# Attention and encoder-row rework: constant softmax term taken out of the products, encoder projection broadcast through DRAM

A Trainium2 kernel in Tile, reviewed for correctness before it was run.

## The reference

~~~python
import numpy as np
import jax
import jax.numpy as jnp
def _softmax(x, axis=-1):
    return jax.nn.softmax(x, axis=axis)
def _gelu(x):
    return jax.nn.gelu(x, approximate=True)
def _silu(x):
    return jax.nn.silu(x)
def _sigmoid(x):
    return jax.nn.sigmoid(x)
def _layernorm(x, axis=-1, eps=1e-05):
    m = jnp.mean(x, axis=axis, keepdims=True)
    v = jnp.var(x, axis=axis, keepdims=True)
    return (x - m) / jnp.sqrt(v + eps)
def _scatter_add(tgt, idx, src, axis=0):
    return tgt.at[idx].add(src)
def _segment_sum(src, seg, n):
    return jax.ops.segment_sum(src, seg, n)
kernel_name = 'mk_decoder_preln_d1_seqx_r4_c02fbc'
def setup_inputs(seed: int=0):
    np.random.seed(seed)
    _w = jnp.asarray
    def _rec_inputs():
        import jax
        import jax.numpy as jnp
        _rk = jax.random.key(seed)
        x = -0.0003929 + 0.9999 * jax.random.normal(jax.random.fold_in(_rk, 1), (16, 256, 256), jnp.float32)
        _lenS = 256 - jax.random.randint(jax.random.fold_in(_rk, 7), (16,), 0, max(1, 256 // 4) + 1, jnp.int32)
        _lenS2 = 256 - jax.random.randint(jax.random.fold_in(_rk, 8), (16,), 0, max(1, 256 // 4) + 1, jnp.int32)
        _ctx_1024P = jax.random.normal(jax.random.fold_in(_rk, 11), (16, 16, 256), jnp.float32)
        _ctx_1024c = jax.random.dirichlet(jax.random.fold_in(_rk, 511), 0.3 * jnp.ones((16,), jnp.float32), (16, 256))
        _ctx_1024t = jnp.einsum('bsk,bkd->bsd', _ctx_1024c, _ctx_1024P)
        _ctx_1024t = _ctx_1024t * jax.lax.rsqrt(jnp.mean(jnp.square(_ctx_1024t)) + 1e-12) * 0.953939
        ctx_1024 = -1.52775e-05 + 0.999936 * (_ctx_1024t + 0.3 * jax.random.normal(jax.random.fold_in(_rk, 611), (16, 256, 256), jnp.float32))
        return (x, ctx_1024)
    x, ctx_1024 = _rec_inputs()
    def _L0_attn_setup():
        import jax, jax.numpy as jnp
        import numpy as np
        DIMS = 256
        HEAD = 16
        HD = DIMS // HEAD
        EPS = 1e-05
        def _freqs_base():
            hd2 = HD // 2
            top = 2595.0 * jnp.log10(jnp.asarray(1.0 + 4000.0 / 200.0, dtype=jnp.float32))
            mel = jnp.power(10.0, jnp.linspace(0.0, top, hd2, dtype=jnp.float32) / 2595.0) - 1.0
            return 200.0 * mel / 1000.0
        def _rope(x, theta):
            T = x.shape[2]
            freqs = theta / 220.0 * _freqs_base()
            ang = jnp.arange(T, dtype=jnp.float32)[:, None] * freqs
            cos, sin = (jnp.cos(ang), jnp.sin(ang))
            xr = x.reshape(*x.shape[:-1], HD // 2, 2)
            a, b = (xr[..., 0], xr[..., 1])
            rot = jnp.stack([a * cos - b * sin, a * sin + b * cos], axis=-1)
            return rot.reshape(x.shape).astype(x.dtype)
        def _taylor_softmax(x):
            t = 1.0 + x + 0.5 * x * x
            return t / jnp.sum(t, axis=-1, keepdims=True)
        key = jax.random.key(seed)
        ks = jax.random.split(key, 4)
        B, T = (1, 512)
        s = 1.0 / np.sqrt(DIMS)
        return {'x': jax.random.normal(ks[0], (B, T, DIMS), dtype=jnp.float32), 'ln_w': jnp.ones((DIMS,), dtype=jnp.float32), 'ln_b': jnp.zeros((DIMS,), dtype=jnp.float32), 'w_q': jax.random.normal(ks[1], (DIMS, DIMS), dtype=jnp.float32) * s, 'w_kv': jax.random.normal(ks[2], (DIMS, 2 * DIMS), dtype=jnp.float32) * s, 'w_o': jax.random.normal(ks[3], (DIMS, DIMS), dtype=jnp.float32) * s, 'theta': jnp.asarray(10000.0, dtype=jnp.float32)}
    _L0_attn_all = _L0_attn_setup()
    _L0_attn_in = {k: v for k, v in _L0_attn_all.items() if k in ('ln_w', 'ln_b', 'w_q', 'w_kv', 'w_o', 'theta')}
    del _L0_attn_all
    def _L0_xattn_setup():
        import jax, jax.numpy as jnp
        import numpy as np
        DIM = 256
        key = jax.random.key(seed)
        k1, k2, k3, k4 = jax.random.split(key, 4)
        decoder_states = jax.random.normal(k1, (32, 128, DIM), dtype=jnp.float32)
        encoder_states = jax.random.normal(k2, (32, 256, DIM), dtype=jnp.float32)
        bound = 1.0 / np.sqrt(2 * DIM)
        mlp_weight = jax.random.uniform(k3, (1, 2 * DIM), minval=-bound, maxval=bound, dtype=jnp.float32)
        mlp_bias = jax.random.uniform(k4, (1,), minval=-bound, maxval=bound, dtype=jnp.float32)
        return {'decoder_states': decoder_states, 'encoder_states': encoder_states, 'step': 0, 'mlp_weight': mlp_weight, 'mlp_bias': mlp_bias}
    _L0_xattn_all = _L0_xattn_setup()
    _L0_xattn_in = {k: v for k, v in _L0_xattn_all.items() if k in ('mlp_weight', 'mlp_bias')}
    del _L0_xattn_all
    def _L0_ffn_setup():
        import jax, jax.numpy as jnp
        import numpy as np
        H = 256
        M = 128
        E = 16
        TOP_K = 2
        SCALE = 2.5
        NORM_TOPK = True
        B, S = (1, 256)
        def _moe(x, gate_w, w_gate, w_up, w_down, ws_gate, ws_up, ws_down):
            T = x.shape[0]
            shared = jax.nn.silu(x @ ws_gate) * (x @ ws_up) @ ws_down
            scores = jax.nn.sigmoid(x.astype(jnp.float32) @ gate_w.T.astype(jnp.float32))
            topk_w, topk_idx = jax.lax.top_k(scores, TOP_K)
            if NORM_TOPK and TOP_K > 1:
                topk_w = topk_w / (topk_w.sum(-1, keepdims=True) + 1e-20)
            topk_w = topk_w * SCALE
            route = jnp.zeros((T, E), topk_w.dtype).at[jnp.arange(T)[:, None], topk_idx].set(topk_w)
            g = jnp.einsum('th,ehm->etm', x, w_gate)
            u = jnp.einsum('th,ehm->etm', x, w_up)
            eo = jnp.einsum('etm,emh->eth', jax.nn.silu(g) * u, w_down)
            routed = jnp.einsum('te,eth->th', route.astype(x.dtype), eo)
            return routed + shared
        key = jax.random.key(seed)
        ks = jax.random.split(key, 8)
        std = 0.02
        return {'hidden_states': jax.random.normal(ks[0], (B, S, H), jnp.float32), 'gate_w': jax.random.normal(ks[1], (E, H), jnp.float32) * std, 'w_gate': jax.random.normal(ks[2], (E, H, M), jnp.float32) * std, 'w_up': jax.random.normal(ks[3], (E, H, M), jnp.float32) * std, 'w_down': jax.random.normal(ks[4], (E, M, H), jnp.float32) * std, 'ws_gate': jax.random.normal(ks[5], (H, M), jnp.float32) * std, 'ws_up': jax.random.normal(ks[6], (H, M), jnp.float32) * std, 'ws_down': jax.random.normal(ks[7], (M, H), jnp.float32) * std}
    _L0_ffn_all = _L0_ffn_setup()
    _L0_ffn_in = {k: v for k, v in _L0_ffn_all.items() if k in ('gate_w', 'w_gate', 'w_up', 'w_down', 'ws_gate', 'ws_up', 'ws_down')}
    del _L0_ffn_all
    return {'x': x, 'ctx_1024': ctx_1024, 'L0_attn_ln_w': _L0_attn_in['ln_w'], 'L0_attn_ln_b': _L0_attn_in['ln_b'], 'L0_attn_w_q': _L0_attn_in['w_q'], 'L0_attn_w_kv': _L0_attn_in['w_kv'], 'L0_attn_w_o': _L0_attn_in['w_o'], 'L0_attn_theta': _L0_attn_in['theta'], 'L0_xattn_mlp_weight': _L0_xattn_in['mlp_weight'], 'L0_xattn_mlp_bias': _L0_xattn_in['mlp_bias'], 'L0_ffn_gate_w': _L0_ffn_in['gate_w'], 'L0_ffn_w_gate': _L0_ffn_in['w_gate'], 'L0_ffn_w_up': _L0_ffn_in['w_up'], 'L0_ffn_w_down': _L0_ffn_in['w_down'], 'L0_ffn_ws_gate': _L0_ffn_in['ws_gate'], 'L0_ffn_ws_up': _L0_ffn_in['ws_up'], 'L0_ffn_ws_down': _L0_ffn_in['ws_down']}
def reference(x, ctx_1024, L0_attn_ln_w, L0_attn_ln_b, L0_attn_w_q, L0_attn_w_kv, L0_attn_w_o, L0_attn_theta, L0_xattn_mlp_weight, L0_xattn_mlp_bias, L0_ffn_gate_w, L0_ffn_w_gate, L0_ffn_w_up, L0_ffn_w_down, L0_ffn_ws_gate, L0_ffn_ws_up, L0_ffn_ws_down):
    import jax
    import jax.numpy as jnp
    def _L0_attn_ref(x, ln_w, ln_b, w_q, w_kv, w_o, theta):
        import jax, jax.numpy as jnp
        import numpy as np
        DIMS = 256
        HEAD = 16
        HD = DIMS // HEAD
        EPS = 1e-05
        def _freqs_base():
            hd2 = HD // 2
            top = 2595.0 * jnp.log10(jnp.asarray(1.0 + 4000.0 / 200.0, dtype=jnp.float32))
            mel = jnp.power(10.0, jnp.linspace(0.0, top, hd2, dtype=jnp.float32) / 2595.0) - 1.0
            return 200.0 * mel / 1000.0
        def _rope(x, theta):
            T = x.shape[2]
            freqs = theta / 220.0 * _freqs_base()
            ang = jnp.arange(T, dtype=jnp.float32)[:, None] * freqs
            cos, sin = (jnp.cos(ang), jnp.sin(ang))
            xr = x.reshape(*x.shape[:-1], HD // 2, 2)
            a, b = (xr[..., 0], xr[..., 1])
            rot = jnp.stack([a * cos - b * sin, a * sin + b * cos], axis=-1)
            return rot.reshape(x.shape).astype(x.dtype)
        def _taylor_softmax(x):
            t = 1.0 + x + 0.5 * x * x
            return t / jnp.sum(t, axis=-1, keepdims=True)
        B, T, _ = x.shape
        mu = jnp.mean(x, axis=-1, keepdims=True)
        var = jnp.mean(jnp.square(x - mu), axis=-1, keepdims=True)
        h = (x - mu) * jax.lax.rsqrt(var + EPS) * ln_w + ln_b
        q = h @ w_q
        kv = h @ w_kv
        k, v = (kv[..., :DIMS], kv[..., DIMS:])
        def to_heads(t):
            return t.reshape(B, T, HEAD, HD).transpose(0, 2, 1, 3)
        q, k, v = (to_heads(q), to_heads(k), to_heads(v))
        scale = HD ** (-0.5)
        q = _rope(q, theta)
        k = _rope(k, theta)
        qk = jnp.einsum('bhkd,bhqd->bhkq', q, k) * scale
        attn = _taylor_softmax(qk)
        wv = jnp.einsum('bhkq,bhqd->bhkd', attn, v)
        wv = wv.transpose(0, 2, 1, 3).reshape(B, T, DIMS)
        return wv @ w_o
    def _L0_xattn_ref(decoder_states, encoder_states, step, mlp_weight, mlp_bias):
        import jax, jax.numpy as jnp
        import numpy as np
        DIM = 256
        w = mlp_weight[0]
        w_enc, w_dec = (w[:DIM], w[DIM:])
        enc_proj = encoder_states @ w_enc
        dec_proj = decoder_states @ w_dec
        attn = dec_proj[:, :, None] + enc_proj[:, None, :] + mlp_bias[0]
        return attn
    def _L0_ffn_ref(hidden_states, gate_w, w_gate, w_up, w_down, ws_gate, ws_up, ws_down):
        import jax, jax.numpy as jnp
        import numpy as np
        H = 256
        M = 128
        E = 16
        TOP_K = 2
        SCALE = 2.5
        NORM_TOPK = True
        B, S = (1, 256)
        def _moe(x, gate_w, w_gate, w_up, w_down, ws_gate, ws_up, ws_down):
            T = x.shape[0]
            shared = jax.nn.silu(x @ ws_gate) * (x @ ws_up) @ ws_down
            scores = jax.nn.sigmoid(x.astype(jnp.float32) @ gate_w.T.astype(jnp.float32))
            topk_w, topk_idx = jax.lax.top_k(scores, TOP_K)
            if NORM_TOPK and TOP_K > 1:
                topk_w = topk_w / (topk_w.sum(-1, keepdims=True) + 1e-20)
            topk_w = topk_w * SCALE
            route = jnp.zeros((T, E), topk_w.dtype).at[jnp.arange(T)[:, None], topk_idx].set(topk_w)
            g = jnp.einsum('th,ehm->etm', x, w_gate)
            u = jnp.einsum('th,ehm->etm', x, w_up)
            eo = jnp.einsum('etm,emh->eth', jax.nn.silu(g) * u, w_down)
            routed = jnp.einsum('te,eth->th', route.astype(x.dtype), eo)
            return routed + shared
        b, s, h = hidden_states.shape
        x = hidden_states.reshape(-1, h)
        out = _moe(x, gate_w, w_gate, w_up, w_down, ws_gate, ws_up, ws_down)
        return out.reshape(b, s, h)
    x = x + _L0_attn_ref(_layernorm(x, axis=-1), L0_attn_ln_w, L0_attn_ln_b, L0_attn_w_q, L0_attn_w_kv, L0_attn_w_o, L0_attn_theta)
    x = x + _L0_xattn_ref(_layernorm(x, axis=-1), ctx_1024, 0, L0_xattn_mlp_weight, L0_xattn_mlp_bias)
    x = x + _L0_ffn_ref(_layernorm(x, axis=-1), L0_ffn_gate_w, L0_ffn_w_gate, L0_ffn_w_up, L0_ffn_w_down, L0_ffn_ws_gate, L0_ffn_ws_up, L0_ffn_ws_down)
    return x
_drawn_inputs = setup_inputs
def setup_inputs(seed=0):
    import zlib
    import numpy as np
    out = dict(_drawn_inputs(seed))
    spreads = {'L0_attn_ln_w': (1.0, 0.6), 'L0_attn_ln_b': (0.0, 0.1)}
    factors = {'L0_ffn_gate_w': 3.358,
     'L0_ffn_w_gate': 3.144,
     'L0_ffn_w_up': 3.116,
     'L0_ffn_w_down': 3.112,
     'L0_ffn_ws_gate': 5.612,
     'L0_ffn_ws_up': 5.49,
     'L0_ffn_ws_down': 5.504}
    for name, (base, spread) in spreads.items():
        noise = np.random.default_rng([zlib.crc32(name.encode()), seed]).standard_normal(out[name].shape)
        drawn = base * np.exp(spread * noise) if base else spread * noise
        out[name] = jnp.asarray(drawn.astype(out[name].dtype))
    for name, factor in factors.items():
        out[name] = (out[name] * factor).astype(out[name].dtype)
    return out
~~~

## The kernel before

This version passed the check below.

~~~python
import math
from contextlib import ExitStack
import numpy as np
import concourse.bass as bass
import concourse.tile as tile
from concourse import mybir
from concourse._compat import with_exitstack
from concourse.bass import ds, ts
from concourse.masks import make_identity
F32 = mybir.dt.float32
AF = mybir.ActivationFunctionType
ALU = mybir.AluOpType
AX = mybir.AxisListType
PSUM = bass.MemoryType.PSUM
P = 128
EPS = 1e-5
HEADS, HD = 16, 16
TOP_SCALE = 2.5
FREQS_BASE = (
    0.0, 0.10897155106067657, 0.2773171067237854, 0.537386953830719,
    0.9391579627990723, 1.5598368644714355, 2.518697738647461, 4.000000953674316,
)
ROUND = 1.5 * 2.0**23
def two_pi_pieces():
    rest, pieces = 2 * math.pi, []
    for bits in (9, 21, 33):
        piece = math.floor(rest * 2.0**bits) / 2.0**bits
        pieces.append(piece)
        rest -= piece
    return pieces + [rest]
@with_exitstack
def decoder_kernel(
    ctx: ExitStack,
    tc: tile.TileContext,
    x: bass.AP,
    ctx_1024: bass.AP,
    ln_w: bass.AP,
    ln_b: bass.AP,
    w_q: bass.AP,
    w_kv: bass.AP,
    w_o: bass.AP,
    theta: bass.AP,
    mlp_weight: bass.AP,
    mlp_bias: bass.AP,
    gate_w: bass.AP,
    w_gate: bass.AP,
    w_up: bass.AP,
    w_down: bass.AP,
    ws_gate: bass.AP,
    ws_up: bass.AP,
    ws_down: bass.AP,
    out: bass.AP,
):
    nc = tc.nc
    B, T, D = x.shape
    E, _, M = w_gate.shape
    KT = D // P
    TT = T // P
    NT = B * TT
    H2 = 2 * HEADS
    GRP = HEADS // 4
    VW = 32
    HALF = HD // 2
    const = ctx.enter_context(tc.tile_pool(name="const", bufs=1))
    xin = ctx.enter_context(tc.tile_pool(name="xin", bufs=3))
    x_all = const.tile([P, NT, D], F32, name="x_all")
    loaded = {}
    def load(b):
        nc.sync.dma_start(out=x_all[:, ts(b, TT)], in_=x[b].rearrange("(t p) d -> p t d", p=P))
        ct = xin.tile([P, TT, D], F32, tag="c", name=f"c_{b}")
        nc.sync.dma_start(out=ct, in_=ctx_1024[b].rearrange("(t p) d -> p t d", p=P))
        loaded[b] = ct
    load(0)
    theta_bc = const.tile([P, 1], F32, name="theta_bc")
    nc.sync.dma_start(out=theta_bc, in_=theta.partition_broadcast(P))
    lnw_sb = const.tile([P, KT], F32, name="lnw_sb")
    lnb_sb = const.tile([P, KT], F32, name="lnb_sb")
    with nc.allow_non_contiguous_dma(reason="a feature to a partition, once"):
        nc.sync.dma_start(out=lnw_sb, in_=ln_w.rearrange("(k p) -> p k", p=P))
        nc.sync.dma_start(out=lnb_sb, in_=ln_b.rearrange("(k p) -> p k", p=P))
    wqkv = const.tile([P, KT, 3 * D], F32, name="wqkv")
    nc.sync.dma_start(out=wqkv[:, :, 0:D], in_=w_q.rearrange("(k p) f -> p k f", p=P))
    nc.sync.dma_start(out=wqkv[:, :, D : 3 * D], in_=w_kv.rearrange("(k p) f -> p k f", p=P))
    mlp_bc = const.tile([P, 2 * D], F32, name="mlp_bc")
    nc.sync.dma_start(out=mlp_bc, in_=mlp_weight[0].partition_broadcast(P))
    bias_bc = const.tile([P, 1], F32, name="bias_bc")
    nc.sync.dma_start(out=bias_bc, in_=mlp_bias.partition_broadcast(P))
    wo_sb = const.tile([P, KT, D], F32, name="wo_sb")
    for k in range(KT):
        half = w_o[ts(k, P)].rearrange("(j two d) f -> two j d f", two=2, d=HD)
        for i in range(2):
            nc.sync.dma_start(out=wo_sb[ts(i, P // 2), k], in_=half[i])
    gate_sb = const.tile([E, D], F32, name="gate_sb")
    nc.sync.dma_start(out=gate_sb, in_=gate_w)
    wg_sb = const.tile([P, E + 1, KT, M], F32, name="wg_sb")
    wu_sb = const.tile([P, E + 1, KT, M], F32, name="wu_sb")
    wd_sb = const.tile([M, E + 1, D], F32, name="wd_sb")
    def load_experts(part, parts):
        n = E // parts
        es = ds(part * n, n)
        for w_sb, w in ((wg_sb, w_gate), (wu_sb, w_up)):
            for e in range(part * n, part * n + n):
                nc.gpsimd.dma_start(out=w_sb[:, e], in_=w[e].rearrange("(k p) m -> p k m", p=P))
        nc.gpsimd.dma_start(out=wd_sb[:, es], in_=w_down[es].rearrange("e m d -> m e d"))
        if part == 0:
            nc.gpsimd.dma_start(out=wg_sb[:, E], in_=ws_gate.rearrange("(k p) m -> p k m", p=P))
            nc.gpsimd.dma_start(out=wu_sb[:, E], in_=ws_up.rearrange("(k p) m -> p k m", p=P))
            nc.gpsimd.dma_start(out=wd_sb[:, E], in_=ws_down)
    ident = const.tile([P, P], F32, name="ident")
    make_identity(nc, ident)
    ones = const.tile([P, T], F32, name="ones")
    nc.vector.memset(ones, 1.0)
    mask = const.tile([P, 2], F32, name="mask")
    for i in range(2):
        nc.vector.tensor_reduce(
            mask[:, i : i + 1], ident.rearrange("p (j two d) -> p two j d", two=2, d=HD)[:, i],
            AX.XY, ALU.add,
        )
    cosf = const.tile([P, TT, HALF, 2], F32, name="cosf")
    sinf = const.tile([P, TT, HALF, 2], F32, name="sinf")
    with tc.tile_pool(name="rope", bufs=1) as rp:
        def col(name):
            return rp.tile([P, 1], F32, name=name)
        q0, big, hi, lo, rem, th = (col(n) for n in ("q0", "big", "hi", "lo", "rem", "th"))
        inv = 1.0 / 220.0
        nc.vector.tensor_scalar(q0, theta_bc, inv, None, ALU.mult)
        nc.vector.tensor_scalar(big, q0, 4097.0, None, ALU.mult)
        nc.vector.tensor_tensor(lo, big, q0, ALU.subtract)
        nc.vector.tensor_tensor(hi, big, lo, ALU.subtract)
        nc.vector.tensor_tensor(lo, q0, hi, ALU.subtract)
        nc.vector.scalar_tensor_tensor(rem, hi, -220.0, theta_bc, ALU.mult, ALU.add)
        nc.vector.scalar_tensor_tensor(rem, lo, -220.0, rem, ALU.mult, ALU.add)
        nc.vector.scalar_tensor_tensor(th, rem, inv, q0, ALU.mult, ALU.add)
        freqs = rp.tile([P, HALF], F32, name="freqs")
        for j, f in enumerate(FREQS_BASE):
            nc.vector.memset(freqs[:, j : j + 1], f)
        nc.vector.tensor_scalar(freqs, freqs, th, None, ALU.mult)
        pos = rp.tile([P, TT], F32, name="pos")
        nc.gpsimd.iota(
            pos, pattern=[[P, TT]], base=0, channel_multiplier=1,
            allow_small_or_imprecise_dtypes=True,
        )
        def angles(name):
            return rp.tile([P, TT, HALF], F32, name=name)
        r, n, nh, c = (angles(k) for k in ("r", "n", "nh", "c"))
        for t in range(TT):
            nc.vector.tensor_scalar(r[:, t], freqs, pos[:, t : t + 1], None, ALU.mult)
        for near in (False, True):
            nc.vector.tensor_scalar(n, r, 1.0 / (2 * math.pi), ROUND, ALU.mult, ALU.add)
            nc.vector.tensor_scalar(n, n, ROUND, None, ALU.subtract)
            if not near:
                nc.vector.tensor_scalar(nh, n, 2.0**-11, ROUND, ALU.mult, ALU.add)
                nc.vector.tensor_scalar(nh, nh, ROUND, 2.0**11, ALU.subtract, ALU.mult)
                nc.vector.tensor_tensor(n, n, nh, ALU.subtract)
            for piece in two_pi_pieces():
                if not near:
                    nc.vector.scalar_tensor_tensor(r, nh, -piece, r, ALU.mult, ALU.add)
                nc.vector.scalar_tensor_tensor(r, n, -piece, r, ALU.mult, ALU.add)
        top = 3.1415925
        nc.vector.tensor_scalar(r, r, top, -top, ALU.min, ALU.max)
        nc.vector.scalar_tensor_tensor(c, r, -1.0, r, ALU.mult, ALU.max)
        nc.vector.tensor_scalar(c, c, -1.0, math.pi / 2, ALU.mult, ALU.add)
        nc.scalar.activation(r, r, AF.Sin)
        nc.scalar.activation(c, c, AF.Sin)
        for i in range(2):
            nc.vector.tensor_scalar(sinf[:, :, :, i], r, 2.0 * i - 1.0, None, ALU.mult)
            nc.vector.tensor_copy(cosf[:, :, :, i], c)
    h3T = const.tile([P, KT, NT * P], F32, name="h3T")
    gateT = const.tile([P, KT, E], F32, name="gateT")
    vaug_bufs = []
    for i in range(2):
        va = const.tile([P, TT, HEADS, VW], F32, name=f"vaug_{i}")
        nc.gpsimd.memset(va, 0.0)
        nc.gpsimd.memset(va[:, :, :, HD : HD + 1], 1.0)
        vaug_bufs.append(va)
    enc = const.tile([P, NT], F32, name="enc")
    neg_half = const.tile([P, TT], F32, name="neg_half")
    nc.vector.memset(neg_half, -0.5)
    with tc.tile_pool(name="work", bufs=2) as work, tc.tile_pool(
        name="small", bufs=4
    ) as small, tc.tile_pool(name="p_sc", bufs=2, space=PSUM) as p_sc, tc.tile_pool(
        name="p_av", bufs=2, space=PSUM
    ) as p_av, tc.tile_pool(name="p_t", bufs=2, space=PSUM) as p_t:
        def stats(src):
            mv = small.tile([P, TT, 2], F32, tag="mv", name="mv")
            for t in range(TT):
                st = small.tile([P, 6], F32, tag="st", name="st")
                nc.vector.bn_stats(st, src[:, t])
                nc.vector.bn_aggr(mv[:, t], st)
            return mv
        def rsqrt_eps(var):
            r = small.tile([P, TT], F32, tag="rs", name="rs")
            nc.gpsimd.tensor_scalar(r, var, 1.0, EPS, ALU.mult, ALU.add)
            nc.gpsimd.tensor_tensor(r, r, neg_half, ALU.pow)
            return r
        def normed(src, mv, r, tag):
            neg = small.tile([P, TT], F32, tag="neg", name="neg")
            nc.gpsimd.tensor_scalar(neg, mv[:, :, 0], -1.0, 1.0, ALU.mult, ALU.mult)
            h = work.tile([P, TT, D], F32, tag=tag, name=tag)
            for t in range(TT):
                nc.gpsimd.tensor_scalar(
                    h[:, t], src[:, t], neg[:, t : t + 1], r[:, t : t + 1], ALU.add, ALU.mult
                )
            return h
        class Sequence:
            def __init__(self, b):
                self.b = b
                self.x = x_all[:, ts(b, TT)]
            def norms(self, step):
                b = self.b
                if step == 0:
                    if b + 1 < B:
                        load(b + 1)
                    if b < 4:
                        load_experts(b, 4)
                    self.mv = stats(self.x)
                elif step == 1:
                    var = self.mv[:, :, 1]
                    r1 = rsqrt_eps(var)
                    v2 = small.tile([P, TT], F32, tag="v2", name="v2")
                    nc.gpsimd.tensor_tensor(v2, r1, r1, ALU.mult)
                    nc.gpsimd.tensor_tensor(v2, v2, var, ALU.mult)
                    r2 = rsqrt_eps(v2)
                    nc.gpsimd.tensor_tensor(r2, r2, r1, ALU.mult)
                    self.h = normed(self.x, self.mv, r2, "h")
                elif step == 2:
                    ct = loaded.pop(b)
                    for t in range(TT):
                        junk = work.tile([P, D], F32, tag="junk", name="junk_c")
                        nc.vector.scalar_tensor_tensor(
                            junk, ct[:, t], 1.0, mlp_bc[:, 0:D], ALU.mult, ALU.mult,
                            accum_out=enc[:, b * TT + t : b * TT + t + 1],
                        )
            def projections(self, step):
                if step == 0:
                    self.hT = work.tile([P, KT, T], F32, tag="hT", name="hT")
                    tp = p_t.tile([P, KT, T], F32, tag="t", name="tp_h")
                    for k in range(KT):
                        for t in range(TT):
                            nc.tensor.transpose(tp[:, k, ts(t, P)], self.h[:, t, ts(k, P)], ident)
                    for k in range(KT):
                        nc.scalar.activation(
                            self.hT[:, k], tp[:, k], AF.Identity,
                            bias=lnb_sb[:, k : k + 1], scale=lnw_sb[:, k : k + 1],
                        )
                    self.qkr = work.tile([P, TT, 2 * D], F32, tag="qkr", name="qkr", bufs=1)
                elif step in (1, 2):
                    self.project_qk(step - 1)
                elif step == 3:
                    self.va = va = vaug_bufs[self.b % 2]
                    pv = p_t.tile([P, TT, D], F32, tag="t", name="pv")
                    for t in range(TT):
                        for k in range(KT):
                            nc.tensor.matmul(
                                pv[:, t], lhsT=self.hT[:, k, ts(t, P)],
                                rhs=wqkv[:, k, 2 * D : 3 * D],
                                start=(k == 0), stop=(k == KT - 1),
                            )
                    for t in range(TT):
                        nc.scalar.copy(
                            va[:, t, :, 0:HD], pv[:, t].rearrange("p (h d) -> p h d", d=HD)
                        )
                elif step == 5:
                    self.qT = work.tile([P, KT, T], F32, tag="qT", name="qT")
                    nc.scalar.copy(self.qT, self.transposed(0))
                elif step == 6:
                    self.kT = kT = work.tile([P, 2, KT, T], F32, tag="kT", name="kT")
                    tp = self.transposed(D)
                    nc.scalar.activation(kT[:, 0], tp, AF.Copy, scale=mask[:, 0:1])
                    nc.vector.tensor_scalar(kT[:, 1], tp, mask[:, 1:2], None, ALU.mult)
            def project_qk(self, t):
                pq = p_t.tile([P, H2, HALF, 2], F32, tag="t", name="pq")
                pq_flat = pq.rearrange("p h i two -> p (h i two)")
                for k in range(KT):
                    nc.tensor.matmul(
                        pq_flat, lhsT=self.hT[:, k, ts(t, P)], rhs=wqkv[:, k, 0 : 2 * D],
                        start=(k == 0), stop=(k == KT - 1),
                    )
                rot = work.tile([P, H2, HD], F32, tag="rot", name="rot")
                m2 = work.tile([P, H2, HALF, 2], F32, tag="m2", name="m2")
                nc.vector.tensor_tensor(
                    rot, pq.rearrange("p h i two -> p h (i two)"),
                    cosf[:, t].rearrange("p i two -> p (i two)").unsqueeze(1)
                    .to_broadcast([P, H2, HD]),
                    ALU.mult,
                )
                nc.vector.tensor_tensor(
                    m2, pq[:, :, :, ::-1],
                    sinf[:, t].unsqueeze(1).to_broadcast([P, H2, HALF, 2]), ALU.mult,
                )
                nc.gpsimd.tensor_tensor(
                    self.qkr[:, t], rot.rearrange("p h d -> p (h d)"),
                    m2.rearrange("p h i two -> p (h i two)"), ALU.add,
                )
            def transposed(self, first):
                tp = p_t.tile([P, KT, T], F32, tag="t", name="tp_qk")
                for k in range(KT):
                    for t in range(TT):
                        nc.tensor.transpose(
                            tp[:, k, ts(t, P)], self.qkr[:, t, ds(first + k * P, P)], ident
                        )
                return tp
            def scores(self, g):
                scs = [p_sc.tile([P, 2, TT, T], F32, tag="sc", name=f"sc_{i}") for i in range(2)]
                for kt in range(TT):
                    for j in range(4):
                        rows = ts(j, 32)
                        nc.tensor.matmul(
                            scs[j // 2][:, j % 2, kt],
                            lhsT=self.kT[rows, g % 2, g // 2, ts(kt, P)],
                            rhs=self.qT[rows, g // 2],
                            start=True, stop=True,
                        )
                self.a = []
                for sc in scs:
                    a = work.tile([P, 2, TT, T], F32, tag="a", name="a", bufs=4)
                    nc.scalar.activation(a, sc, AF.Square, bias=1.0, scale=HD**-0.5)
                    self.a.append(a)
            def products(self, g, a):
                if g == 0:
                    self.xs = work.tile([P, GRP, T], F32, tag="xs", name="xs", bufs=1)
                if g % 2 == 0:
                    self.av = p_av.tile([P, 2, T], F32, tag="av", name="av")
                av = self.av
                for kt in range(TT):
                    for rhs in ("ones", "a"):
                        for j in range(4):
                            head = 8 * (g // 2) + 2 * j + g % 2
                            nc.tensor.matmul(
                                av[ts(j, 32), g % 2], lhsT=self.va[:, kt, head],
                                rhs=ones if rhs == "ones" else a[j // 2][:, j % 2, kt],
                                start=(kt == 0 and rhs == "ones"),
                                stop=(kt == TT - 1 and rhs == "a"),
                            )
                if g == 1:
                    nc.scalar.copy(self.xs[:, 0:2], av)
                elif g == 3:
                    nc.vector.tensor_copy(self.xs[:, 2:4], av)
            def rest(self, step):
                x1 = self.x
                if step in (2, 3):
                    self.normalise(step - 2)
                elif step == 5:
                    self.wvT = work.tile([P, KT, T], F32, tag="hT", name="wvT")
                    tp = p_t.tile([P, KT, T], F32, tag="t", name="tp_wv")
                    for k in range(KT):
                        for q in range(TT):
                            nc.tensor.transpose(
                                tp[:, k, ts(q, P)],
                                self.wv[:, q].rearrange("p h d -> p (h d)")[:, ts(k, P)], ident,
                            )
                    nc.scalar.copy(self.wvT, tp)
                elif step == 6:
                    py = p_t.tile([P, TT, D], F32, tag="t", name="py")
                    for q in range(TT):
                        for k in range(KT):
                            nc.tensor.matmul(
                                py[:, q], lhsT=self.wvT[:, k, ts(q, P)], rhs=wo_sb[:, k],
                                start=(k == 0), stop=(k == KT - 1),
                            )
                    nc.vector.tensor_tensor(x1, py, x1, ALU.add)
                    mv = stats(x1)
                    dec = small.tile([P, TT], F32, tag="dec", name="dec")
                    for t in range(TT):
                        junk = work.tile([P, D], F32, tag="junk", name="junk_d")
                        nc.vector.scalar_tensor_tensor(
                            junk, x1[:, t], mv[:, t, 0:1], mlp_bc[:, D : 2 * D],
                            ALU.subtract, ALU.mult, accum_out=dec[:, t : t + 1],
                        )
                    r = rsqrt_eps(mv[:, :, 1])
                    nc.gpsimd.tensor_tensor(dec, dec, r, ALU.mult)
                    nc.gpsimd.tensor_scalar(dec, dec, bias_bc, 0.0, ALU.add, ALU.add)
                    self.dec = dec
                elif step == 7:
                    pe = p_t.tile([P, T], F32, tag="t", name="pe")
                    for t in range(TT):
                        n = self.b * TT + t
                        nc.tensor.matmul(
                            pe[:, ts(t, P)], lhsT=enc[:, n : n + 1].to_broadcast([P, P]),
                            rhs=ident, start=True, stop=True,
                        )
                    for t in range(TT):
                        nc.vector.scalar_tensor_tensor(
                            x1[:, t], x1[:, t], self.dec[:, t : t + 1], pe, ALU.add, ALU.add
                        )
                    mv = stats(x1)
                    self.h3 = normed(x1, mv, rsqrt_eps(mv[:, :, 1]), "h3")
            def normalise(self, q):
                if q == 0:
                    self.wv = work.tile([P, TT, HEADS, HD], F32, tag="wv", name="wv", bufs=1)
                xt_ps = p_t.tile([P, HEADS, VW], F32, tag="t", name="xt_ps")
                for g in range(GRP):
                    nc.tensor.transpose(
                        xt_ps[:, ts(g, 4)].rearrange("p h d -> p (h d)"),
                        self.xs[:, g, ts(q, P)], ident,
                    )
                rec = small.tile([P, HEADS], F32, tag="rec", name="rec")
                nc.vector.reciprocal(rec, xt_ps[:, :, HD])
                nc.vector.tensor_tensor(
                    self.wv[:, q], xt_ps[:, :, 0:HD],
                    rec.unsqueeze(2).to_broadcast([P, HEADS, HD]), ALU.mult,
                )
            def transpose_h3(self, step):
                if step == 4:
                    tp = p_t.tile([P, KT, T], F32, tag="t", name="tp_h3")
                    for k in range(KT):
                        for t in range(TT):
                            nc.tensor.transpose(tp[:, k, ts(t, P)], self.h3[:, t, ts(k, P)], ident)
                    nc.scalar.copy(h3T[:, :, ts(self.b, T)], tp)
        tpg = p_t.tile([P, KT, E], F32, tag="t", name="tp_g")
        for k in range(KT):
            nc.tensor.transpose(tpg[:, k], gate_sb[:, ts(k, P)], ident[:E, :E])
        nc.vector.tensor_copy(gateT, tpg)
        seqs, pending = {}, None
        for i in range(B + 4):
            if i < B:
                seqs[i] = Sequence(i)
            a, p, c, r, h = (seqs.get(i - lag) for lag in range(5))
            for step in range(8):
                if step % 2 == 0:
                    if c:
                        c.scores(step // 2)
                else:
                    if pending:
                        s, g, squares = pending
                        s.products(g, squares)
                    pending = (c, step // 2, c.a) if c else None
                if r:
                    r.rest(step)
                if p:
                    p.projections(step)
                if h:
                    h.transpose_h3(step)
                if a:
                    a.norms(step)
            seqs.pop(i - 4, None)
    route = const.tile([P, NT, E], F32, name="route")
    with tc.tile_pool(name="router", bufs=1) as rt, tc.tile_pool(
        name="p_r", bufs=1, space=PSUM
    ) as p_r:
        pl = p_r.tile([P, NT, E], F32, name="pl")
        for t in range(NT):
            for k in range(KT):
                nc.tensor.matmul(
                    pl[:, t], lhsT=h3T[:, k, ts(t, P)], rhs=gateT[:, k],
                    start=(k == 0), stop=(k == KT - 1),
                )
        s = rt.tile([P, NT, E], F32, name="s")
        nc.scalar.activation(s, pl, AF.Sigmoid)
        rev = rt.tile([P, E], F32, name="rev")
        nc.gpsimd.iota(
            rev, pattern=[[-1, E]], base=E, channel_multiplier=0,
            allow_small_or_imprecise_dtypes=True,
        )
        def wide(ap):
            return ap.unsqueeze(2).to_broadcast([P, NT, E])
        tops, hots = [], []
        for i in range(2):
            top = rt.tile([P, NT], F32, name=f"top_{i}")
            first = rt.tile([P, NT], F32, name=f"first_{i}")
            hot = rt.tile([P, NT, E], F32, name=f"hot_{i}")
            nc.vector.tensor_reduce(top, s, AX.X, ALU.max)
            nc.vector.tensor_tensor(hot, s, wide(top), ALU.is_equal)
            nc.vector.tensor_tensor(
                hot, hot, rev.unsqueeze(1).to_broadcast([P, NT, E]), ALU.mult
            )
            nc.vector.tensor_reduce(first, hot, AX.X, ALU.max)
            nc.vector.tensor_tensor(hot, hot, wide(first), ALU.is_equal)
            if i == 0:
                nc.vector.scalar_tensor_tensor(s, hot, -4.0, s, ALU.mult, ALU.add)
            tops.append(top)
            hots.append(hot)
        norm = rt.tile([P, NT], F32, name="norm")
        nc.vector.tensor_tensor(norm, tops[0], tops[1], ALU.add)
        nc.vector.tensor_scalar(norm, norm, 1e-20, None, ALU.add)
        nc.vector.reciprocal(norm, norm)
        for top, hot in zip(tops, hots):
            nc.vector.tensor_tensor(top, top, norm, ALU.mult)
            nc.vector.tensor_scalar(top, top, TOP_SCALE, None, ALU.mult)
            nc.vector.tensor_tensor(hot, hot, wide(top), ALU.mult)
        nc.vector.tensor_tensor(route, hots[0], hots[1], ALU.add)
    TB = 4
    out_t = out.rearrange("b (t p) d -> p (b t) d", p=P)
    with tc.tile_pool(name="ew", bufs=3) as ew, tc.tile_pool(
        name="p_gu", bufs=2, space=PSUM
    ) as p_gu, tc.tile_pool(name="p_eo", bufs=4, space=PSUM) as p_eo:
        def hidden(blk, e):
            cols = ts(blk, TB * P)
            pg = p_gu.tile([M, TB * P], F32, tag="g", name="pg")
            pu = p_gu.tile([M, TB * P], F32, tag="u", name="pu")
            for ps, w in ((pg, wg_sb), (pu, wu_sb)):
                for k in range(KT):
                    nc.tensor.matmul(
                        ps, lhsT=w[:, e, k], rhs=h3T[:, k, cols],
                        start=(k == 0), stop=(k == KT - 1),
                    )
            hid = ew.tile([M, TB * P], F32, tag="hid", name="hid")
            nc.scalar.activation(hid, pg, AF.Silu)
            nc.vector.tensor_tensor(hid, hid, pu, ALU.mult)
            return hid
        def add_out(blk, e, hid):
            for half in range(TB // 2):
                eo = p_eo.tile([P, 2, D], F32, tag="eo", name="eo")
                for i in range(2):
                    nc.tensor.matmul(
                        eo[:, i], lhsT=hid[:, ts(2 * half + i, P)], rhs=wd_sb[:, e],
                        start=True, stop=True,
                    )
                t0 = blk * TB + 2 * half
                if e == E:
                    nc.vector.tensor_tensor(x_all[:, ds(t0, 2)], x_all[:, ds(t0, 2)], eo, ALU.add)
                    continue
                for i in range(2):
                    acc = x_all[:, t0 + i]
                    nc.vector.scalar_tensor_tensor(
                        acc, eo[:, i], route[:, t0 + i, e : e + 1], acc, ALU.mult, ALU.add
                    )
        work_list = [(blk, e) for blk in range(NT // TB) for e in (E, *range(E))]
        hid_next = hidden(*work_list[0])
        for i, (blk, e) in enumerate(work_list):
            hid = hid_next
            if i + 1 < len(work_list):
                hid_next = hidden(*work_list[i + 1])
            add_out(blk, e, hid)
            if e == E - 1:
                nc.sync.dma_start(out=out_t[:, ts(blk, TB)], in_=x_all[:, ts(blk, TB)])
_INS = [
    "x", "ctx_1024", "L0_attn_ln_w", "L0_attn_ln_b", "L0_attn_w_q", "L0_attn_w_kv", "L0_attn_w_o",
    "L0_attn_theta", "L0_xattn_mlp_weight", "L0_xattn_mlp_bias", "L0_ffn_gate_w", "L0_ffn_w_gate",
    "L0_ffn_w_up", "L0_ffn_w_down", "L0_ffn_ws_gate", "L0_ffn_ws_up", "L0_ffn_ws_down",
]
def kernel(**inputs):
    import concourse.bacc as bacc
    from concourse.bass_utils import run_bass_kernel_spmd
    nc = bacc.Bacc("TRN2", target_bir_lowering=False, num_devices=1)
    arrays, args = {}, []
    for name in _INS:
        a = np.ascontiguousarray(inputs[name])
        if a.ndim == 0:
            a = a.reshape(1)
        arrays[f"in_{name}_dram"] = a
        args.append(
            nc.dram_tensor(
                f"in_{name}_dram", a.shape, mybir.dt.from_np(a.dtype), kind="ExternalInput"
            ).ap()
        )
    shape = inputs["x"].shape
    args.append(nc.dram_tensor("out_dram", shape, F32, kind="ExternalOutput").ap())
    with tile.TileContext(nc) as tc:
        decoder_kernel(tc, *args)
    r = run_bass_kernel_spmd(nc, [arrays], core_ids=[0])
    return r.results[0]["out_dram"]
~~~

## The change

The Taylor softmax weight is half of 1 + (1+s)², so the constant part of the numerator is the sum of all value rows and the constant part of the denominator is T. The change drops the matmuls against `ones`. It gets the value sum from one small matmul on token sums that the ScalarE evacuation of `hT` accumulates for free, and it adds `vsum` and `T` during normalisation. The encoder projection is written to a DRAM row per sequence and read back broadcast over partitions, which replaces two PE matmuls and a PSUM tile per sequence.

~~~diff
--- before.py
+++ after.py
@@ -172,8 +172,9 @@
         va = const.tile([P, TT, HEADS, VW], F32, name=f"vaug_{i}")
         nc.gpsimd.memset(va, 0.0)
         nc.gpsimd.memset(va[:, :, :, HD : HD + 1], 1.0)
         vaug_bufs.append(va)
+    enc_rows = nc.dram_tensor("enc_rows", [B, T], F32, kind="Internal").ap()
     enc = const.tile([P, NT], F32, name="enc")
     neg_half = const.tile([P, TT], F32, name="neg_half")
     nc.vector.memset(neg_half, -0.5)
     with tc.tile_pool(name="work", bufs=2) as work, tc.tile_pool(
@@ -230,19 +231,26 @@
                         nc.vector.scalar_tensor_tensor(
                             junk, ct[:, t], 1.0, mlp_bc[:, 0:D], ALU.mult, ALU.mult,
                             accum_out=enc[:, b * TT + t : b * TT + t + 1],
                         )
+                elif step == 4:
+                    with nc.allow_non_contiguous_dma(reason="a word to a token"):
+                        nc.sync.dma_start(
+                            out=enc_rows[b].rearrange("(t p) -> p t", p=P), in_=enc[:, ts(b, TT)]
+                        )
             def projections(self, step):
                 if step == 0:
                     self.hT = work.tile([P, KT, T], F32, tag="hT", name="hT")
                     tp = p_t.tile([P, KT, T], F32, tag="t", name="tp_h")
                     for k in range(KT):
                         for t in range(TT):
                             nc.tensor.transpose(tp[:, k, ts(t, P)], self.h[:, t, ts(k, P)], ident)
+                    self.hsum = small.tile([P, KT], F32, tag="hsum", name="hsum")
                     for k in range(KT):
                         nc.scalar.activation(
                             self.hT[:, k], tp[:, k], AF.Identity,
                             bias=lnb_sb[:, k : k + 1], scale=lnw_sb[:, k : k + 1],
+                            accum_out=self.hsum[:, k : k + 1],
                         )
                     self.qkr = work.tile([P, TT, 2 * D], F32, tag="qkr", name="qkr", bufs=1)
                 elif step in (1, 2):
                     self.project_qk(step - 1)
@@ -259,8 +267,19 @@
                     for t in range(TT):
                         nc.scalar.copy(
                             va[:, t, :, 0:HD], pv[:, t].rearrange("p (h d) -> p h d", d=HD)
                         )
+                elif step == 4:
+                    ps = p_t.tile([P, HEADS, HD], F32, tag="t", name="ps_vsum")
+                    for k in range(KT):
+                        nc.tensor.matmul(
+                            ps.rearrange("p h d -> p (h d)"),
+                            lhsT=self.hsum[:, k : k + 1].to_broadcast([P, P]),
+                            rhs=wqkv[:, k, 2 * D : 3 * D],
+                            start=(k == 0), stop=(k == KT - 1),
+                        )
+                    self.vsum = work.tile([P, HEADS, HD], F32, tag="vsum", name="vsum", bufs=3)
+                    nc.scalar.copy(self.vsum, ps)
                 elif step == 5:
                     self.qT = work.tile([P, KT, T], F32, tag="qT", name="qT")
                     nc.scalar.copy(self.qT, self.transposed(0))
                 elif step == 6:
@@ -322,23 +341,26 @@
                 if g % 2 == 0:
                     self.av = p_av.tile([P, 2, T], F32, tag="av", name="av")
                 av = self.av
                 for kt in range(TT):
-                    for rhs in ("ones", "a"):
-                        for j in range(4):
-                            head = 8 * (g // 2) + 2 * j + g % 2
-                            nc.tensor.matmul(
-                                av[ts(j, 32), g % 2], lhsT=self.va[:, kt, head],
-                                rhs=ones if rhs == "ones" else a[j // 2][:, j % 2, kt],
-                                start=(kt == 0 and rhs == "ones"),
-                                stop=(kt == TT - 1 and rhs == "a"),
-                            )
+                    for j in range(4):
+                        head = 8 * (g // 2) + 2 * j + g % 2
+                        nc.tensor.matmul(
+                            av[ts(j, 32), g % 2], lhsT=self.va[:, kt, head],
+                            rhs=a[j // 2][:, j % 2, kt],
+                            start=(kt == 0), stop=(kt == TT - 1),
+                        )
                 if g == 1:
                     nc.scalar.copy(self.xs[:, 0:2], av)
                 elif g == 3:
                     nc.vector.tensor_copy(self.xs[:, 2:4], av)
             def rest(self, step):
                 x1 = self.x
+                if step == 0:
+                    self.enc_row = work.tile([P, T], F32, tag="enc_row", name="enc_row")
+                    nc.sync.dma_start(
+                        out=self.enc_row, in_=enc_rows[self.b].partition_broadcast(P)
+                    )
                 if step in (2, 3):
                     self.normalise(step - 2)
                 elif step == 5:
                     self.wvT = work.tile([P, KT, T], F32, tag="hT", name="wvT")
@@ -371,15 +393,9 @@
                     nc.gpsimd.tensor_tensor(dec, dec, r, ALU.mult)
                     nc.gpsimd.tensor_scalar(dec, dec, bias_bc, 0.0, ALU.add, ALU.add)
                     self.dec = dec
                 elif step == 7:
-                    pe = p_t.tile([P, T], F32, tag="t", name="pe")
-                    for t in range(TT):
-                        n = self.b * TT + t
-                        nc.tensor.matmul(
-                            pe[:, ts(t, P)], lhsT=enc[:, n : n + 1].to_broadcast([P, P]),
-                            rhs=ident, start=True, stop=True,
-                        )
+                    pe = self.enc_row
                     for t in range(TT):
                         nc.vector.scalar_tensor_tensor(
                             x1[:, t], x1[:, t], self.dec[:, t : t + 1], pe, ALU.add, ALU.add
                         )
@@ -394,11 +410,15 @@
                         xt_ps[:, ts(g, 4)].rearrange("p h d -> p (h d)"),
                         self.xs[:, g, ts(q, P)], ident,
                     )
                 rec = small.tile([P, HEADS], F32, tag="rec", name="rec")
-                nc.vector.reciprocal(rec, xt_ps[:, :, HD])
+                nc.vector.tensor_scalar(rec, xt_ps[:, :, HD], float(T), None, ALU.add)
+                nc.vector.reciprocal(rec, rec)
                 nc.vector.tensor_tensor(
-                    self.wv[:, q], xt_ps[:, :, 0:HD],
+                    self.wv[:, q], xt_ps[:, :, 0:HD], self.vsum, ALU.add
+                )
+                nc.vector.tensor_tensor(
+                    self.wv[:, q], self.wv[:, q],
                     rec.unsqueeze(2).to_broadcast([P, HEADS, HD]), ALU.mult,
                 )
             def transpose_h3(self, step):
                 if step == 4:
~~~

## The check

The check is the build for the chip, then a run in the instruction-level simulator with its race detector on. The run must end, and the outputs must be finite and agree with the reference within bounds. The ways it can end:

A. it passes
B. a data race: two accesses to the same memory (SBUF, PSUM or DRAM) that nothing orders, a PSUM bank conflict among them
C. a semaphore race: a wait that different increments can meet, or an increment or clear that is not ordered with a wait and can change what the wait sees
D. deadlock or hang: instructions wait on each other for ever, whether the build finds the cycle, the simulator stops, or the run times out
E. NaN or inf turns up in an output or on the way
F. wrong values: finite, but they differ from the reference by more than the check allows
G. a read of memory that was never written or still holds another tile's data, or an access out of bounds
H. the build refuses the kernel: no space, an operand or instruction that the hardware rules do not allow, or a check of the builder such as low-precision accumulation
I. the chip stops the program with an error

## The review, before the run

**SBUF space (riskiest).** The change only adds SBUF: `vsum` is 1024 B × `bufs=3`, `enc_row` is 1024 B × the pool's 2, and `hsum` is 32 B × 4. That is 5248 B per partition. `ones` is no longer read but keeps its 1024 B.

Bytes per partition while `work` is open, with small tiles padded to 32 B:
- const: `x_all` 32768, `h3T` 32768, `wg_sb`, `wu_sb` and `wd_sb` 3 × 17408 = 52224, `vaug` 8192, `wqkv` 6144, `mlp_bc` 2048, `wo_sb` 2048, `route` 2048, `gate_sb` 1024, `ones` 1024, `ident` 512, and about 700 of small tiles. The sum is 141504.
- xin: 3 × 2048 = 6144.
- work before: eight tags of 4096 in all (`h`, `hT`, `qkr`, `rot`, `m2`, `qT`, `xs`, `h3`), `a` 16384, `kT` 8192, `junk` 2048, `wv` 2048. The sum is 61440, and 66560 after the change.
- small: 1024 before, 1152 after.

The total was 210112 and becomes 215360. The Trainium skill's SBUF page gives 224 KiB per partition less a 16 KiB descriptor scratch, about 208 KiB or 212992 B. The old kernel fits with 2880 B to spare. The new one is 2368 B over.

If `route` is not charged while `work` is open, the total is 213312, still 320 B over. Only by also dropping the 32 B padding does it squeeze in. The `bufs=1` on `qkr`, `xs` and `wv` fits an author already near this limit.

**DRAM round trip.** `enc_rows` is a raw `nc.dram_tensor`, not a tile of a DRAM pool. The write is in `norms` step 4 of trip b and the read in `rest` step 0 of trip b+3, both on `nc.sync`. The Trainium skill's DMA page says that one queue does not order a read after an earlier write; only the completion semaphore does. If access tracking covers raw DRAM tensors, the read waits. If not, no data dependency waits for the write, because `enc` columns are never rewritten. For b = 15 only three more sync DMAs follow the write before the loop ends, the last being the read itself, so lane reuse would not help there. This is the second doubt.

**Slots.** `vsum` is made in trip b+1 step 4 and last read in trip b+3 step 3, so three slots suffice. `enc_row` lives for steps 0 to 7 of one trip, and `hsum` within one trip. None can form a cycle.

**PSUM.** `p_sc` takes 2 × 2 banks, `p_av` 2 and `p_t` 2, which makes 8 as before. `ps_vsum` is 1 KiB in tag "t". It replaces `pe`, so no bank is added. The score products still open with `start=(kt == 0)` per column quadrant. The even group in a bank has finished before the odd group's start clears the bits. Safe.

**Algebra.** Numerator: Σ(1+a)v = `vsum` + Σa·v. Denominator: T + Σa, with Σa from the ones column at `HD`, which `scalar.copy` into `0:HD` never overwrites. `vsum` = Σₜh·w_v comes out on every partition through `to_broadcast([P, P])`. `hsum` sums the affine output `hT`, so `ln_b` is included. Correct in fp32.

**Uninitialised reads.** `accum_out` fills one column of `hsum` per k, and both columns are written before the matmul. `vsum` is fully copied before `normalise`. `wv` is written by the add before the in-place multiply.

**Layouts.** `enc[:, ts(b, TT)]` is [P, 2] against `"(t p) -> p t"`, so token order is t·128+p, the order that `pe` had. The word-sized writes are under `allow_non_contiguous_dma`. The broadcast read follows the form used for `mlp_bc`.

**Operands.** Each new VectorE add takes one PSUM input (`xt_ps`) and one from SBUF or an immediate, which is allowed.

Least trust: the two added `work` tags, `vsum` with `bufs=3` and `enc_row`, in a partition with 2880 B left.

Chances: A 0.27, B 0.16, C 0.01, D 0.01, E 0.01, F 0.02, G 0.02, H 0.49, I 0.01.

Forecast: H.

## The result

The version was refused by the build.

~~~text
ValueError: Not enough space for pool "work" with 65 kb per partition, max_allocated=0 in MemoryType.SB. There was 63.65625 kb per partition left
  Pool allocated at kernel.py:180
  line 570, in kernel: decoder_kernel(tc, *args)
~~~

## The repair

A later version passed the same check. Against the failing version:

~~~diff
--- before.py
+++ after.py
@@ -62,7 +62,7 @@
     VW = 32
     HALF = HD // 2
     const = ctx.enter_context(tc.tile_pool(name="const", bufs=1))
-    xin = ctx.enter_context(tc.tile_pool(name="xin", bufs=3))
+    xin = ctx.enter_context(tc.tile_pool(name="xin", bufs=2))
     x_all = const.tile([P, NT, D], F32, name="x_all")
     loaded = {}
     def load(b):
@@ -108,8 +108,6 @@
             nc.gpsimd.dma_start(out=wd_sb[:, E], in_=ws_down)
     ident = const.tile([P, P], F32, name="ident")
     make_identity(nc, ident)
-    ones = const.tile([P, T], F32, name="ones")
-    nc.vector.memset(ones, 1.0)
     mask = const.tile([P, 2], F32, name="mask")
     for i in range(2):
         nc.vector.tensor_reduce(
@@ -277,8 +275,12 @@
                             rhs=wqkv[:, k, 2 * D : 3 * D],
                             start=(k == 0), stop=(k == KT - 1),
                         )
-                    self.vsum = work.tile([P, HEADS, HD], F32, tag="vsum", name="vsum", bufs=3)
-                    nc.scalar.copy(self.vsum, ps)
+                    self.vsum = work.tile([P, HEADS, HD], F32, tag="vsum", name="vsum", bufs=2)
+                    for i in range(2):
+                        nc.scalar.copy(
+                            self.vsum[:, ts(i, 8)].rearrange("p (two j) d -> p two j d", two=2),
+                            ps[:, ts(i, 8)].rearrange("p (j two) d -> p two j d", two=2),
+                        )
                 elif step == 5:
                     self.qT = work.tile([P, KT, T], F32, tag="qT", name="qT")
                     nc.scalar.copy(self.qT, self.transposed(0))
~~~

## Which parts matter

Each of these was run through the same check:

- only the part of the repair at lines 65 to 65 (from `xin = ctx.enter_context(tc.tile_pool(name="xin", bufs=3))`) of the failing version: was refused by the build ("ValueError: Not enough space for pool "small" with 1.125 kb per partition, max_allocated=0 in MemoryType.SB. There was 0.65625 kb per partition left /   Pool allocated at kernel.py:180 /   line 570, in kernel: decoder_kernel(tc, *args)")
- only the part of the repair at lines 111 to 112 (from `ones = const.tile([P, T], F32, name="ones")`) of the failing version: was refused by the build, as before
- only the part of the repair at lines 280 to 281 (from `self.vsum = work.tile([P, HEADS, HD], F32, tag="vsum", name="vsum", bu`) of the failing version: was refused by the build, as before
- the repair without its part at lines 65 to 65 (from `xin = ctx.enter_context(tc.tile_pool(name="xin", bufs=3))`) of the failing version: was refused by the build ("ValueError: Not enough space for pool "small" with 1.125 kb per partition, max_allocated=0 in MemoryType.SB. There was 0.65625 kb per partition left /   Pool allocated at kernel.py:178 /   line 572, in kernel: decoder_kernel(tc, *args)")
- the repair without its part at lines 111 to 112 (from `ones = const.tile([P, T], F32, name="ones")`) of the failing version: passed the check
- the repair without its part at lines 280 to 281 (from `self.vsum = work.tile([P, HEADS, HD], F32, tag="vsum", name="vsum", bu`) of the failing version: gave wrong values ("output 0 (16, 256, 256): relative error 6.338e-02 (under 2e-2 is asked for); farthest at (3, 202, 36): -6.559372901916504 for -3.09145450592041")

## Why

The build refuses the kernel because the added SBUF tiles do not fit. The change puts two tags into `work`: `vsum` at 1024 B with `bufs=3`, and `enc_row` at 1024 B with the pool's `bufs=2`. Together they raise `work` from 60 KiB to 65 KiB. `hsum` adds 32 B × 4 to `small`, which grows from 1 KiB to 1.125 KiB.

The message gives 63.65625 KiB left when `work` is opened, so `work` alone is 1.34375 KiB short. The old version needed 60 + 1 = 61 KiB of the same space and had 2.65625 KiB to spare. The new one needs 66.125 KiB, which is 2.46875 KiB too much. `work` is opened before `small`, so it is named first.

The repair changes three amounts:

- `xin` at `bufs=2` frees one `c` slot, 2 KiB.
- Removing the unused `ones` frees 1 KiB.
- `vsum` at `bufs=2` takes 1 KiB off `work`.

The runs of parts agree with this arithmetic:

- `xin` alone leaves 65.65625 KiB. `work` fits and 0.65625 KiB remains for a `small` of 1.125, as printed.
- `ones` alone gives 64.65625 against 65, and the `vsum` part alone gives 63.65625 against 64. Both are refused.
- Without the `xin` part, 64.65625 − 64 again leaves 0.65625, as printed.
- Without the `ones` part, 65.65625 − 64 leaves 1.65625, enough for `small`, and the version passes.

So, for the space, `xin` is necessary among these parts, together with 1 KiB from either of the other two. The removal of `ones` is not needed in the passing combination. These lines really reclaim memory. Two `c` slots are enough, because `ct` of trip b is last read in step 2 of trip b and its slot is next wanted by `load` in trip b+1. Two `vsum` slots are enough, because `rest` step 3 of a trip precedes `projections` step 4 of the same trip in code order.

A second fault hid behind the refusal. The repair without its `vsum` part builds, then gives "relative error 6.338e-02". The heads in `xs` and `wv` are not in natural order. In `products`, group g and row block j hold `head = 8 * (g // 2) + 2 * j + g % 2`, and `normalise` lays the groups out with `ts(g, 4)`. Positions 0 to 7 therefore hold heads 0, 2, 4, 6, 1, 3, 5, 7, and `wo_sb` is loaded to match with `"(j two d) f -> two j d f"`.

The failing version fills `vsum` with `nc.scalar.copy(self.vsum, ps)`, in the natural order of `w_kv`'s columns. Six heads of every eight receive another head's value sum. The repair's copies, from the view `"p (j two) d -> p two j d"` into `"p (two j) d -> p two j d"`, put each sum where `wv` wants it. That cures the values.

The order change and `bufs=2` were run only as one part. The layout argument says that the copy order mends the values and the slot count does not; that split was not run. The smallest repair that the runs support is the `xin` line plus the `vsum` part.

The `enc_rows` write and its read back are unchanged in the passing versions, so their ordering caused neither failure; the `enc_row` tile that receives the read does account for 2 KiB of the shortage. The evidence does not settle which small allocations account for the last 160 B between the review's tally of what precedes `work` and the tool's figure, if 208 KiB is the budget.

## On a chip

The shortage is a real limit: the Trainium skill's SBUF page gives about 208 KiB usable per partition on trn2, and the build stops before there is a program to run. The head order of `vsum` would give wrong numbers on a chip as well, since it lies in the code's own layout and not in any checker.

## The review in hindsight

The forecast H was right, and the partition sum decided it. Its 66560 B for `work` is exactly the tool's 65 kb, and its 1152 B for `small` is the 1.125 kb of the partial runs. Its total overrun of 2368 B was 160 B below the 2528 B that the tool's numbers give. The case in which `route` is not charged while `work` is open does not fit the 63.65625 kb left, if 208 KiB is the budget.

There is one real flaw. "`vsum` = Σₜh·w_v comes out on every partition" led to "Correct in fp32" and a chance of 0.02 for F. The sum was checked as a sum, and its head order was taken for granted. The line `head = 8 * (g // 2) + 2 * j + g % 2` beside `xt_ps[:, ts(g, 4)]`, or the rearrange that loads `wo_sb`, shows that position 1 of `wv` is head 2 while position 1 of `vsum` is head 1.

A smaller point is that "three slots suffice" for `vsum` was true, but two do, which was part of the way out.

## What to carry to other kernels

When a change adds tiles to a pool, multiply every tag of the pool, old and new, by its `bufs` and compare the whole sum with what the earlier pools leave; pools opened later need their share too. Each slot count should come from the trips and steps between write and last read, because a spare slot may be the space that is missing. When a term is moved out of a matmul and added later, check that it has the layout of the tensor it now meets, head order included. A build refusal can hide wrong values, so the code behind it still needs reading.
